# A change to a kernel

A Trainium2 kernel in raw Bass. Each change is traced through the code before it is run; then its result is given, and at the end why.

## The inputs

From the reference program:

~~~python
kernel_name = 'mk_vit_tower_cls_d1_tok_img1024_r4_167cc9'
~~~

The reference program's inputs, by name, type and shape:

~~~text
x: float32 [32, 3, 96, 96]
cls_tok: float32 [1, 1, 256]
L0_tok_W: float32 [768, 256]
L0_tok_b: float32 [256]
L0_tok_cls_token: float32 [1, 1, 256]
L0_tok_pos_emb: float32 [37, 256]
L0_attn_qkv_w: float32 [768, 256]
L0_attn_qkv_b: float32 [768]
L0_attn_o_w: float32 [256, 256]
L0_attn_o_b: float32 [256]
L0_attn_q_norm_w: float32 [16]
L0_attn_q_norm_b: float32 [16]
L0_attn_k_norm_w: float32 [16]
L0_attn_k_norm_b: float32 [16]
L0_ffn_w_gate: int32 [768, 256]
L0_ffn_w_up: int32 [768, 256]
L0_ffn_w_down: int32 [256, 768]
~~~

## The kernel

This version passes the check below. Parts that the changes do not touch are left out, as marked.

~~~python
from contextlib import ExitStack
import concourse.bass as bass
from concourse import mybir
from concourse.alu_op_type import AluOpType as ALU
ACT = mybir.ActivationFunctionType
F32 = mybir.dt.float32
F16 = mybir.dt.float16
I32 = mybir.dt.int32
AX = mybir.AxisListType
P = 128
BANK = 512
IMAGES, CH, SIDE, PATCH = 32, 3, 96, 16
GRID = SIDE // PATCH
EMB = 256
KE = EMB // P
TOK = GRID * GRID + 2
FEAT = CH * PATCH * PATCH
KF = FEAT // P
HALF = PATCH // 2
GI = 3
GT = GI * TOK
NG = -(-IMAGES // GI)
LAST_ROWS = (IMAGES - GI * (NG - 1)) * TOK
XIMG = 16
XROWS = XIMG * GRID
XTILES = IMAGES // XIMG
HEADS, HD = 16, 16
QKV = 3 * EMB
HG = 2
HR = P // HG // HD
PAIR = 2 * TOK
NPAIR = HEADS // 2
HID = 768
MT = HID // P
CG = 3
NCH = NG // CG
LN_EPS = 1e-5
RSQRT_MAGIC = float(0x5F3759DF)
NEWTON_TURNS = 3
NEWTON_OPS = 3 * NEWTON_TURNS + 1
QUANT = 1.0 / 127.0
XSCALE = 2.0 ** 11
HSCALE = 2.0 ** -3
class Group:
    def __init__(self, i, c):
        self.n = 2 * i + c
        self.buf = c % 2
        self.turn = i + c // 2
        self.real = not isinstance(self.n, int) or 0 <= self.n < NG
def positive(n):
    return not isinstance(n, int) or n > 0
def vit_kernel(nc, x, cls_tok, w_emb, b_emb, cls_token, pos_emb, qkv_w, qkv_b, o_w, o_b,
               qn_w, qn_b, kn_w, kn_b, w_gate, w_up, w_down, out):
    with ExitStack() as ctx:
        def sb(name, shape, dt=F32):
            return ctx.enter_context(nc.sbuf_tensor(name, shape, dt))
        def sem(name):
            return ctx.enter_context(nc.semaphore(name))
        ident = sb("ident", [P, P])
        ident16 = sb("ident16", [P, P], F16)
        xrow = sb("xrow", [P, XTILES, CH, PATCH, GRID, PATCH])
        xcut = sb("xcut", [P, CH, 2, GRID, HALF * PATCH])
        xpt = sb("xpt", [P, KF, NG * GI, TOK])
        xs = sb("xs", [P, 2, KF, GT])
        wemb = sb("wemb", [P, CH, 2, EMB])
        wqkv_raw = sb("wqkv_raw", [P, QKV // P, EMB])
# ... lines 67 to 90 left out
        ve_qk = sb("ve_qk", [P, 2 * HEADS])
        rstd_qk = sb("rstd_qk", [P, 2, 2 * HEADS])
        newton = sb("newton", [P, 2 * HEADS])
# ... lines 94 to 103 left out
        h2 = sb("h2", [P, NG, EMB])
# ... lines 105 to 110 left out
        x2hi = sb("x2hi", [P, KE, NG * GT], F16)
        x2lo = sb("x2lo", [P, KE, NG * GT], F16)
        wraw = xrow.rearrange("p t c a w b -> p t (c a w b)")[:, 0].bitcast(I32).rearrange("p (n e) -> p n e", n=3)
        w16 = sb("w16", [P, 3, MT * EMB], F16)
        wgt = sb("wgt", [P, KE, HID], F16)
        wut = sb("wut", [P, KE, HID], F16)
        wdt = sb("wdt", [P, MT, EMB], F16)
        sil = sb("sil", [P, 2, CG * GT])
        hf = sb("hf", [P, 2, CG * GT])
        hhi = sb("hhi", [P, 2, CG * GT], F16)
        hlo = sb("hlo", [P, 2, CG * GT], F16)
        def bank(name):
            return ctx.enter_context(nc.psum_tensor(name, [P, BANK], F32))
        score_ps = ctx.enter_context(nc.psum_tensor("score_ps", [P, HG, BANK], F32))
        spare_ps = ctx.enter_context(nc.psum_tensor("spare_ps", [P, 2, BANK], F32))
        ptq_ps0, ptq_ps1, out_ps, emb_ps = bank("ptq_ps0"), bank("ptq_ps1"), bank("out_ps"), bank("emb_ps")
        x_banks = [score_ps[:, 0], score_ps[:, 1], spare_ps[:, 0], spare_ps[:, 1]]
        x_loaded = [sem(f"x_loaded{t}") for t in range(XTILES)]
        wemb_loaded, wqkv_loaded, wo_loaded = sem("wemb_loaded"), sem("wqkv_loaded"), sem("wo_loaded")
# ... lines 130 to 138 left out
        xs_loaded = [sem(f"xs_loaded{b}") for b in range(2)]
# ... lines 140 to 147 left out
        newton_done = sem("newton_done")
        ve_qk_done, rstd_qk_done, qkn_done, qkt_evac = sem("ve_qk_done"), sem("rstd_qk_done"), sem("qkn_done"), sem("qkt_evac")
        max_done, sub_done, exp_done, sum_done = sem("max_done"), sem("sub_done"), sem("exp_done"), sem("sum_done")
        rsum_done, probs_ready, pt_evac, ot_evac = sem("rsum_done"), sem("probs_ready"), sem("pt_evac"), sem("ot_evac")
        h2_kept = sem("h2_kept")
        h2_ready, stats2_done, mv2_done, ve2_done = sem("h2_ready"), sem("stats2_done"), sem("mv2_done"), sem("ve2_done")
        rstd2_done, xn2_done, x2hi_done, x2lo_done = sem("rstd2_done"), sem("xn2_done"), sem("x2hi_done"), sem("x2lo_done")
        w16_ready, fwt_done, fwt_evac = sem("w16_ready"), sem("fwt_done"), sem("fwt_evac")
        gu_done, silu_done, hf_done = sem("gu_done"), sem("silu_done"), sem("hf_done")
        hhi_done, hlo_done, down_done = sem("hhi_done"), sem("hlo_done"), sem("down_done")
        y_ready, y_stored = sem("y_ready"), sem("y_stored")
        out_rows = out.rearrange("b t e -> (b t) e")
        FW_SETS = MT * KE
        FW_BATCH = 4
        QKT_EVACS = 1 + HR
        XT_WP = 3
        XT_BATCHES = KF * (GRID // XT_WP)
        W_BATCHES = (QKV // P) * KE // 4 + KE * KE // 4
        AHEAD, BEHIND = 2, 2
        steady = (NG - AHEAD - BEHIND) // 2
        def x_bank(n):
            return x_banks[n % 4] if n < XT_BATCHES else x_banks[2 + n % 2]
        def slots(eng, run_slot, before_slot):
            for s in range(-AHEAD, BEHIND):
                before_slot.get(s, lambda: None)()
                run_slot(0, s)
            with eng.Fori(0, steady) as i:
                run_slot(i, BEHIND)
                run_slot(i, BEHIND + 1)
            for s in range(BEHIND + 2 * steady, NG + BEHIND):
                run_slot(0, s)
        def x_turned(n):
            return x_bank(n)[:, 0:XT_WP * XROWS].rearrange("p (wp b hp) -> p wp b hp", wp=XT_WP, b=XIMG)
# ... lines 181 to 186 left out
        def _(sp):
            x_dram = x.rearrange("b c (hp p1) w -> b hp c (p1 w)", p1=PATCH)
            xrow_flat = xrow.rearrange("p t c a w b -> p t c (a w b)")
            def load_x(t):
                for c in range(CH):
                    sp.dma_start(xrow_flat[0:XROWS, t, c], x_dram[t * XIMG:(t + 1) * XIMG, :, c]).then_inc(x_loaded[t], 16)
            load_x(0)
            sp.dma_start(wqkv_raw[:], qkv_w.rearrange("(t p) k -> p t k", p=P)).then_inc(wqkv_loaded, 16)
            sp.dma_start(wo_raw[:], o_w.rearrange("(t p) k -> p t k", p=P)).then_inc(wo_loaded, 16)
            w_dram = w_emb.rearrange("(h p c) e -> p h (c e)", h=2, p=P)
            for hh in range(2):
                sp.dma_start(wemb[:, :, hh, :], w_dram[:, hh].rearrange("p (c e) -> p c e", c=CH)).then_inc(wemb_loaded, 16)
            for n, v in enumerate((qn_w, qn_b, kn_w, kn_b)):
                sp.dma_start(lnp[:, n:n + 1], v.partition_broadcast(P // HD).rearrange("r (d a) -> r d a", a=1)).then_inc(cols_loaded, 16)
            load_x(1)
            sp.wait_ge(xcut_ready, KF)
            for n, w in enumerate((w_gate, w_up)):
                sp.dma_start(wraw[:, n].rearrange("p (t k) -> p t k", t=MT), w.rearrange("(t p) k -> p t k", p=P)).then_inc(ffn_loaded[n], 16)
            sp.dma_start(wraw[:, 2].rearrange("p (t k) -> p t k", t=KE), w_down.rearrange("(t p) k -> p t k", p=P)).then_inc(ffn_loaded[2], 16)
            def move_v(g):
                if not g.real:
                    return
                count = g.n + 1
                sp.wait_ge(v_ready, count)
                sp.wait_ge(v2_free, count)
                for im in range(GI):
                    for hp in range(2):
                        sp.dma_start(v2[hp * TOK:(hp + 1) * TOK, g.buf, im, hp * HD:(hp + 1) * HD], vt[im * TOK:(im + 1) * TOK, g.buf, hp]).then_inc(v_moved[g.buf], 16)
            def slot(i, s):
                move_v(Group(i, s + 1))
            slots(sp, slot, {})
            for g in range(NG):
                sp.wait_ge(y_ready, g + 1)
                rows = GT if g < NG - 1 else LAST_ROWS
                sp.dma_start(out_rows[g * GT:g * GT + rows], h2[0:rows, g]).then_inc(y_stored, 16)
            sp.wait_ge(y_stored, 16 * NG)
        @block.gpsimd
        def _(pool):
            nc.gpsimd.memset(ident[:], 0.0).then_inc(ident_zero, 1)
            pool.wait_ge(ident_zero, 1)
            nc.gpsimd.affine_select(out=ident[:], in_=ident[:], compare_op=ALU.not_equal, fill=1.0, base=0,
                                    pattern=[[-1, P]], channel_multiplier=1).then_inc(ident_ready, 1)
            nc.gpsimd.memset(tok_pos[:], 0.0).then_inc(rows_zeroed, 1)
            nc.gpsimd.memset(xpt.rearrange("p k b t -> p k b t")[:, :, IMAGES:NG * GI, :], 0.0)
            nc.gpsimd.memset(xpt[:, :, 0:IMAGES, 0:2], 0.0).then_inc(xpt_zeroed, 1)
            nc.gpsimd.memset(mhalf[:], -0.5).then_inc(consts_ready, 1)
            nc.gpsimd.memset(qm[:], 0.0).then_inc(qm_zeroed, 1)
            for b in range(2):
                nc.gpsimd.memset(v2[:, b], 0.0).then_inc(v2_free, 1)
            pool.wait_ge(rows_zeroed, 1)
            for im in range(GI):
                r = im * TOK
                pool.dma_start(tok_pos[r + 1:r + TOK], pos_emb).then_inc(rows_loaded, 16)
                pool.dma_start(tok_add[r:r + 1], cls_tok.rearrange("a b e -> (a b) e")).then_inc(rows_loaded, 16)
                pool.dma_start(tok_add[r + 1:r + 2], cls_token.rearrange("a b e -> (a b) e")).then_inc(rows_loaded, 16)
                pool.dma_start(tok_add[r + 2:r + TOK], b_emb.partition_broadcast(TOK - 2)).then_inc(rows_loaded, 16)
            pool.dma_start(bqkv[0:GT], qkv_b.partition_broadcast(GT)).then_inc(rows_loaded, 16)
            pool.dma_start(bo[0:GT], o_b.partition_broadcast(GT)).then_inc(rows_loaded, 16)
            def residual(g):
                if not g.real:
                    return
                pool.wait_ge(h_ready, g.n + 1)
                nc.gpsimd.tensor_tensor(h2[0:GT, g.n], h_emb[0:GT, g.buf], bo[0:GT], ALU.add).then_inc(res_ready, 1)
            def rstd_of_tokens(g):
                if not g.real:
                    return
                pool.wait_ge(ve1_done, g.n + 1)
                nc.gpsimd.tensor_tensor(rstd1[0:GT, g.buf:g.buf + 1], ve1[0:GT, g.buf:g.buf + 1],
                                        mhalf[0:GT], ALU.pow).then_inc(rstd1_done, 1)
            def rstd_of_residual(g):
                if not g.real:
                    return
                pool.wait_ge(ve2_done, g.n + 1)
                nc.gpsimd.tensor_tensor(rstd2[0:GT], ve2[0:GT], mhalf[0:GT], ALU.pow).then_inc(rstd2_done, 1)
            def keep_residual(g):
                if not g.real:
                    return
                pool.wait_ge(h2_ready, g.n + 1)
                nc.gpsimd.tensor_copy(h2[0:GT, g.n], hcur[0:GT]).then_inc(h2_kept, 1)
            def norm_qk(g):
                if not g.real:
                    return
                pool.wait_ge(rstd_qk_done, g.n + 1)
                view = qk[0:GT, g.buf].rearrange("p (h d) -> p h d", d=HD)
                nc.gpsimd.tensor_tensor(view, view, rstd_qk[0:GT, g.buf].unsqueeze(2).to_broadcast([GT, 2 * HEADS, HD]),
                                        ALU.mult).then_inc(qkn_done, 1)
            def norm_probs(g):
                if not g.real:
                    return
                pool.wait_ge(rsum_done, g.n + 1)
                view = prob[0:GT, g.buf].rearrange("p j h k -> p (j h) k")
                nc.gpsimd.tensor_tensor(view, view, rsum[0:GT, g.buf].unsqueeze(2).to_broadcast([GT, HEADS, TOK]),
                                        ALU.mult).then_inc(probs_ready, 1)
            pool.wait_ge(rows_loaded, 16 * (4 * GI + 2))
            def slot(i, s):
                rstd_of_tokens(Group(i, s + 2))
                residual(Group(i, s + 2))
                norm_qk(Group(i, s + 1))
                norm_probs(Group(i, s))
                rstd_of_residual(Group(i, s - 1))
                keep_residual(Group(i, s - 1))
            def cast_ffn_weights():
                for w in range(3):
                    pool.wait_ge(ffn_loaded[w], 16)
                    nc.gpsimd.tensor_copy(w16[:, w], wraw[:, w]).then_inc(w16_ready, 1)
            slots(pool, slot, {1: cast_ffn_weights})
        @block.tensor
        def _(pe):
# ... lines 295 to 333 left out
            def turn_xn1(g):
                if not g.real:
                    return
                pe.wait_ge(xn1_done, g.n + 1)
                for k in range(KE):
                    mm = pe.transpose(emb_ps[:, k * GT:(k + 1) * GT], xn1[0:GT, g.buf, k * P:(k + 1) * P], ident[0:GT, 0:GT])
                mm.then_inc(x1t_done, 1)
# ... lines 341 to 402 left out
            def project_out(g):
                if not g.real:
                    return
                pe.wait_ge(ot_evac, g.n + 1)
                for k in range(KE):
                    mm = pe.matmul(out_ps[0:GT, 0:EMB], ot[:, k], wo[:, k], start=(k == 0), stop=(k == KE - 1))
                mm.then_inc(o_done, 1)
            def turn_xn2(g):
                if not g.real:
                    return
                pe.wait_ge(xn2_done, g.n + 1)
                for k in range(KE):
                    mm = pe.transpose(out_ps[:, k * GT:(k + 1) * GT], xn2[0:GT, k * P:(k + 1) * P], ident[0:GT, 0:GT])
                mm.then_inc(x2t_done, 1)
            def slot(i, s):
                embed(Group(i, s + 2))
                turn_probs(Group(i, s - 1))
                turn_xn2(Group(i, s - 2))
                scores(Group(i, s))
                turn_xn1(Group(i, s + 2))
                attend(Group(i, s - 1))
                turn_qk(Group(i, s + 1))
                project_qkv(Group(i, s + 2))
                project_out(Group(i, s - 1))
            def turn_ffn_weights():
                pe.wait_ge(ident16_ready, 1)
                pe.wait_ge(w16_ready, 3)
                for b in range(3 * FW_SETS // FW_BATCH):
# ... lines 431 to 433 left out
                    if b >= 2:
                        pe.wait_ge(fwt_evac, b - 1)
                    for q in range(FW_BATCH):
                        w, n = divmod(b * FW_BATCH + q, FW_SETS)
                        src = w16[:, w, n * P:(n + 1) * P]
                        mm = pe.transpose(spare_ps[:, b % 2].bitcast(F16)[:, q * P:(q + 1) * P], src, ident16[:])
                    mm.then_inc(fwt_done, 1)
            slots(pe, slot, {0: lambda: turn_x(1), 1: turn_ffn_weights})
            pe.wait_ge(sub_done, NG)
            pe.wait_ge(fwt_evac, 3 * FW_SETS // FW_BATCH)
            pe.wait_ge(x2lo_done, NG)
            pe.wait_ge(pt_evac, 2 * NG)
            acc = (ptq_ps0, ptq_ps1, out_ps)
            def gate_up(c, m, groups):
                T = groups * GT
                n = c * MT + m
                if positive(n - 1):
                    pe.wait_ge(hf_done, n - 1)
                for gate_or_up, w in ((score_ps, wgt), (spare_ps, wut)):
                    step = 0
                    for k in range(KE):
                        for part in (x2hi, x2lo):
                            mm = pe.matmul(gate_or_up[:, m % 2, 0:T], w[:, k, m * P:(m + 1) * P], part[:, k, bass.ds(c * (CG * GT), T)],
                                           start=(step == 0), stop=(step == 2 * KE - 1))
                            step += 1
                mm.then_inc(gu_done, 1)
            def down(c, m, groups):
                pe.wait_ge(hhi_done, c * MT + m + 1)
                pe.wait_ge(hlo_done, c * MT + m + 1)
                if m == 0 and positive(c):
                    pe.wait_ge(y_ready, c * CG)
                for q in range(groups):
                    for part in (hhi, hlo):
                        mm = pe.matmul(acc[q][0:GT, 0:EMB], part[:, m % 2, q * GT:(q + 1) * GT], wdt[:, m],
                                       start=(m == 0 and part is hhi), stop=(m == MT - 1 and part is hlo))
                mm.then_inc(down_done, 1)
            def chunk(c, groups):
                for m in range(MT):
                    gate_up(c, m, groups)
                    if m >= 1:
                        down(c, m - 1, groups)
                down(c, MT - 1, groups)
            chunk(0, CG)
            with pe.Fori(1, NCH) as c:
                chunk(c, CG)
            chunk(NCH, NG - NCH * CG)
        @block.scalar
        def _(act):
            def evac_x(t):
                for n in range(t * XT_BATCHES, (t + 1) * XT_BATCHES, 2):
                    act.wait_ge(xt_done, n + 1)
                    nc.scalar.copy(x_patches(n), x_turned(n)).then_inc(xt_evac_act, 1)
            evac_x(0)
            for m in range(4):
                act.wait_ge(wt_done, m + 1)
                nc.scalar.copy(wqkv[:, m // 2, (m % 2) * 3 * P:(m % 2 + 1) * 3 * P], (ptq_ps0, ptq_ps1)[m % 2][:, 0:3 * P]).then_inc(wt_evac, 1)
            for m in range(4, 6):
                act.wait_ge(wt_done, m + 1)
# ... lines 492 to 497 left out
            def load_xs(g):
                if not g.real:
                    return
                if positive(g.n - 1):
                    act.wait_ge(emb_done, g.n - 1)
                act.dma_start(xs[:, g.buf], xpt.rearrange("p k b t -> p k (b t)")[:, :, bass.ds(g.n * GT, GT)]).then_inc(xs_loaded[g.buf], 16)
# ... lines 504 to 511 left out
            def exponentials(g):
                if not g.real:
                    return
                act.wait_ge(sub_done, g.n + 1)
                view = prob[0:GT, g.buf].rearrange("p j h k -> p (j h k)")
                nc.scalar.activation(view, view, ACT.Exp, scale=float(HD) ** -0.5).then_inc(exp_done, 1)
# ... lines 518 to 524 left out
            def evac_x1t(g):
                if not g.real:
                    return
                act.wait_ge(x1t_done, g.n + 1)
                nc.scalar.copy(x1t[:, g.buf], emb_ps[:, 0:KE * GT].rearrange("p (k t) -> p k t", k=KE)).then_inc(x1t_evac, 1)
# ... lines 530 to 541 left out
            def squares(g):
                if not g.real:
                    return
                act.wait_ge(qk_ready, g.n + 1)
                if positive(g.n):
                    act.wait_ge(ss_done, g.n)
                nc.scalar.activation(sq[0:GT], qk[0:GT, g.buf], ACT.Square).then_inc(sq_done, 1)
            def high_x2(g):
                if not g.real:
                    return
                act.wait_ge(x2t_done, g.n + 1)
                nc.scalar.copy(x2hi[:, :, bass.ds(g.n * GT, GT)], out_ps[:, 0:KE * GT].rearrange("p (k t) -> p k t", k=KE)).then_inc(x2hi_done, 1)
            def slot(i, s):
                evac_pt(Group(i, s - 1))
                high_x2(Group(i, s - 2))
                evac_x1t(Group(i, s + 2))
                exponentials(Group(i, s))
                evac_ot(Group(i, s - 1))
                evac_qkt(Group(i, s + 1))
                load_xs(Group(i, s + 3))
                squares(Group(i, s + 2))
            def evac_later_x():
                evac_x(1)
                act.wait_ge(xt_evac_act, XTILES * XT_BATCHES // 2)
                act.wait_ge(xt_evac_dve, XTILES * XT_BATCHES // 2)
            def evac_ffn_weights():
                for b in range(3 * FW_SETS // FW_BATCH):
                    act.wait_ge(fwt_done, b + 1)
                    w, n = divmod(b * FW_BATCH, FW_SETS)
                    src = spare_ps[:, b % 2].bitcast(F16)[:, 0:FW_BATCH * P]
                    if w < 2:
                        dst = (wgt, wut)[w].rearrange("p k (m c) -> p m k c", c=P)[:, n // KE:(n + FW_BATCH) // KE]
                        nc.scalar.copy(dst, src.rearrange("p (m k c) -> p m k c", k=KE, c=P)).then_inc(fwt_evac, 1)
                    else:
                        for q in range(FW_BATCH):
                            k, m = divmod(n + q, MT)
                            cp = nc.scalar.copy(wdt[:, m, k * P:(k + 1) * P], src[:, q * P:(q + 1) * P])
                        cp.then_inc(fwt_evac, 1)
            load_xs(Group(0, 0))
            slots(act, slot, {0: evac_later_x, 1: evac_ffn_weights})
            def chunk(c, groups):
                T = groups * GT
                for m in range(MT):
                    n = c * MT + m
                    act.wait_ge(gu_done, n + 1)
                    if positive(n - 1):
                        act.wait_ge(hf_done, n - 1)
                    nc.scalar.activation(sil[:, m % 2, 0:T], score_ps[:, m % 2, 0:T], ACT.Silu, scale=QUANT / XSCALE).then_inc(silu_done, 1)
                    act.wait_ge(hf_done, n + 1)
                    if positive(n - 1):
                        act.wait_ge(down_done, n - 1)
                    nc.scalar.copy(hhi[:, m % 2, 0:T], hf[:, m % 2, 0:T]).then_inc(hhi_done, 1)
            chunk(0, CG)
            with act.Fori(1, NCH) as c:
                chunk(c, CG)
            chunk(NCH, NG - NCH * CG)
        @block.vector
        def _(dve):
            dve.wait_ge(ident_ready, 1)
            nc.vector.tensor_copy(ident16[:], ident[:]).then_inc(ident16_ready, 1)
            for p in range(HR):
                cols = ident.rearrange("p (j q d) -> p j q d", q=HR, d=HD)[:, :, p]
                nc.vector.tensor_reduce(par[:, p:p + 1], cols, AX.XY, ALU.add).then_inc(par_ready, 1)
            def cut_and_evac_x(t):
                dve.wait_ge(x_loaded[t], 16 * CH)
# ... lines 607 to 659 left out
            def token_variance(g):
                if not g.real:
                    return
                nc.vector.bn_aggr(mv1[0:GT, g.buf], stats1[0:GT, g.buf]).then_inc(mv1_done, 1)
                dve.wait_ge(mv1_done, g.n + 1)
                nc.vector.tensor_scalar(ve1[0:GT, g.buf:g.buf + 1], mv1[0:GT, g.buf, 1:2], LN_EPS, None, ALU.add).then_inc(ve1_done, 1)
# ... lines 666 to 690 left out
            def residual_variance(g):
                if not g.real:
                    return
                nc.vector.bn_aggr(mv2[0:GT], stats2[0:GT]).then_inc(mv2_done, 1)
                dve.wait_ge(mv2_done, g.n + 1)
                nc.vector.tensor_scalar(ve2[0:GT], mv2[0:GT, 1:2], LN_EPS, XSCALE ** -2, ALU.add, ALU.mult).then_inc(ve2_done, 1)
            def norm_residual(g):
                if not g.real:
                    return
                dve.wait_ge(rstd2_done, g.n + 1)
                nc.vector.tensor_scalar(xn2[0:GT], hcur[0:GT], mv2[0:GT, 0:1], rstd2[0:GT], ALU.subtract, ALU.mult).then_inc(xn2_done, 1)
# ... lines 702 to 712 left out
            def sum_squares(g):
                if not g.real:
                    return
                dve.wait_ge(sq_done, g.n + 1)
                nc.vector.tensor_reduce(ss[0:GT, g.buf], sq[0:GT].rearrange("p (h d) -> p h d", d=HD), AX.X, ALU.add).then_inc(ss_done, 1)
            def variance_qk(g):
                if not g.real:
                    return
                dve.wait_ge(ss_done, g.n + 1)
                nc.vector.tensor_scalar(ve_qk[0:GT], ss[0:GT, g.buf], 1.0 / HD, LN_EPS, ALU.mult, ALU.add).then_inc(ve_qk_done, 1)
            def rstd_heads(g):
                if not g.real:
                    return
                y, half, v = rstd_qk[0:GT, g.buf], newton[0:GT], ve_qk[0:GT]
                base = g.n * NEWTON_OPS
                dve.wait_ge(ve_qk_done, g.n + 1)
                if positive(g.n - 1):
                    dve.wait_ge(qkn_done, g.n - 1)
                nc.vector.tensor_scalar(half.bitcast(I32), v.bitcast(I32), 1, None, ALU.arith_shift_right).then_inc(newton_done, 1)
                dve.wait_ge(newton_done, base + 1)
                nc.vector.tensor_scalar(y.bitcast(I32), half.bitcast(I32), -1.0, RSQRT_MAGIC, ALU.mult, ALU.add).then_inc(newton_done, 1)
                for t in range(NEWTON_TURNS):
                    dve.wait_ge(newton_done, base + 3 * t + 2)
                    nc.vector.scalar_tensor_tensor(out=half, in0=y, scalar=-0.5, in1=y, op0=ALU.mult, op1=ALU.mult).then_inc(newton_done, 1)
                    dve.wait_ge(newton_done, base + 3 * t + 3)
                    nc.vector.tensor_tensor(half, half, v, ALU.mult).then_inc(newton_done, 1)
                    dve.wait_ge(newton_done, base + 3 * t + 4)
                    nc.vector.scalar_tensor_tensor(out=y, in0=half, scalar=1.5, in1=y, op0=ALU.add, op1=ALU.mult)\
                        .then_inc(newton_done if t < NEWTON_TURNS - 1 else rstd_qk_done, 1)
            def low_x2(g):
                if not g.real:
                    return
                dve.wait_ge(x2hi_done, g.n + 1)
                nc.vector.tensor_tensor(x2lo[:, :, bass.ds(g.n * GT, GT)], out_ps[:, 0:KE * GT].rearrange("p (k t) -> p k t", k=KE),
                                        x2hi[:, :, bass.ds(g.n * GT, GT)], ALU.subtract).then_inc(x2lo_done, 1)
            def slot(i, s):
                embedded, attended = Group(i, s + 2), Group(i, s - 1)
                embed_tokens(embedded)
                if embedded.real:
                    dve.wait_ge(stats1_done, embedded.n + 1)
                low_x2(Group(i, s - 2))
                token_variance(embedded)
                rstd_heads(Group(i, s + 1))
                norm_tokens(embedded)
                shift_scores(Group(i, s))
                sum_probs(Group(i, s))
                bias_qkv(embedded)
                add_attention(attended)
                if attended.real:
                    dve.wait_ge(stats2_done, attended.n + 1)
                sum_squares(embedded)
                residual_variance(attended)
                variance_qk(embedded)
                norm_residual(attended)
            slots(dve, slot, {0: lambda: cut_and_evac_x(1)})
            dve.wait_ge(h2_kept, NG)
            acc = (ptq_ps0, ptq_ps1, out_ps)
            def chunk(c, groups):
                T = groups * GT
                for m in range(MT):
                    n = c * MT + m
                    dve.wait_ge(silu_done, n + 1)
                    if positive(n - 1):
                        dve.wait_ge(hhi_done, n - 1)
                    nc.vector.scalar_tensor_tensor(out=hf[:, m % 2, 0:T], in0=spare_ps[:, m % 2, 0:T], scalar=QUANT / XSCALE * HSCALE,
                                                   in1=sil[:, m % 2, 0:T], op0=ALU.mult, op1=ALU.mult).then_inc(hf_done, 1)
                    dve.wait_ge(hhi_done, n + 1)
                    nc.vector.tensor_tensor(hlo[:, m % 2, 0:T], hf[:, m % 2, 0:T], hhi[:, m % 2, 0:T], ALU.subtract).then_inc(hlo_done, 1)
                dve.wait_ge(down_done, (c + 1) * MT)
                for q in range(groups):
                    row = h2[0:GT, c * CG + q]
                    nc.vector.scalar_tensor_tensor(out=row, in0=acc[q][0:GT, 0:EMB], scalar=QUANT / HSCALE,
                                                   in1=row, op0=ALU.mult, op1=ALU.add).then_inc(y_ready, 1)
            chunk(0, CG)
            with dve.Fori(1, NCH) as c:
                chunk(c, CG)
            chunk(NCH, NG - NCH * CG)
_INS = ["x", "cls_tok", "L0_tok_W", "L0_tok_b", "L0_tok_cls_token", "L0_tok_pos_emb", "L0_attn_qkv_w", "L0_attn_qkv_b",
        "L0_attn_o_w", "L0_attn_o_b", "L0_attn_q_norm_w", "L0_attn_q_norm_b", "L0_attn_k_norm_w", "L0_attn_k_norm_b",
        "L0_ffn_w_gate", "L0_ffn_w_up", "L0_ffn_w_down"]
def kernel(**inputs):
# ... lines 794 to 798 left out
    for name in _INS:
        a = _np.ascontiguousarray(inputs[name])
        arrays[f"in_{name}"] = a
        args.append(nc.dram_tensor(f"in_{name}", a.shape, mybir.dt.from_np(a.dtype), kind="ExternalInput").ap())
    args.append(nc.dram_tensor("out_0", (IMAGES, TOK, EMB), F32, kind="ExternalOutput").ap())
# ... lines 804 to 807 left out
~~~

## The check

Each version is built for the chip and then run in the instruction-level simulator with its race detector on. The run must end, and the outputs must be finite and agree with the reference within bounds. A version can fail by a data race, a semaphore race, a deadlock, NaN or inf, wrong values, a read of memory that it has not written, or a refusal by the build. The simulator fills memory that was never written with NaN and refuses most reads of bytes that still belong to an earlier tile. The race detector takes semaphore waits and drains, with what follows from them, as order. Queue order serves between TensorE's matmuls and transposes, except in the row-tile case below; on another engine it does not order a compute instruction's write after an earlier compute instruction's read, whatever the distance. It also counts as data races, when nothing orders them, two engines on one PSUM bank and 32-partition quadrant, reads included; two matmuls from different row tiles of one tiling mode into one bank and quadrant; and two Pool instructions in which different Q7 cores both read or both write the same 16 partitions, the cores being counted from each operand's start partition. A wait on an engine's compute instruction covers its earlier compute instructions. Most reads of SBUF or PSUM bytes last written under another tensor's name are refused, padding included.

## Change 1, to the kernel above

~~~diff
--- before.py
+++ after.py
@@ -32,11 +32,12 @@
 NPAIR = HEADS // 2
 HID = 768
 MT = HID // P
-CG = 3
-NCH = NG // CG
+CG = 2
+NCH = -(-NG // CG)
 LN_EPS = 1e-5
 RSQRT_MAGIC = float(0x5F3759DF)
 NEWTON_TURNS = 3
+FFN_SLOT = 3
 NEWTON_OPS = 3 * NEWTON_TURNS + 1
 QUANT = 1.0 / 127.0
 XSCALE = 2.0 ** 11
@@ -47,6 +48,12 @@
         self.buf = c % 2
         self.turn = i + c // 2
         self.real = not isinstance(self.n, int) or 0 <= self.n < NG
+class Chunk:
+    def __init__(self, i, s):
+        self.n = i + (s - FFN_SLOT) // 2
+        known = isinstance(self.n, int)
+        self.real = not known or 0 <= self.n < NCH
+        self.groups = min(CG, NG - CG * self.n) if known else CG
 def positive(n):
     return not isinstance(n, int) or n > 0
 def vit_kernel(nc, x, cls_tok, w_emb, b_emb, cls_token, pos_emb, qkv_w, qkv_b, o_w, o_b,
@@ -60,7 +67,7 @@
         ident16 = sb("ident16", [P, P], F16)
         xrow = sb("xrow", [P, XTILES, CH, PATCH, GRID, PATCH])
         xcut = sb("xcut", [P, CH, 2, GRID, HALF * PATCH])
-        xpt = sb("xpt", [P, KF, NG * GI, TOK])
+        xpt = sb("xpt", [P, KF, (NG + 1) * GI, TOK])
         xs = sb("xs", [P, 2, KF, GT])
         wemb = sb("wemb", [P, CH, 2, EMB])
         wqkv_raw = sb("wqkv_raw", [P, QKV // P, EMB])
@@ -115,7 +122,8 @@
         wgt = sb("wgt", [P, KE, HID], F16)
         wut = sb("wut", [P, KE, HID], F16)
         wdt = sb("wdt", [P, MT, EMB], F16)
-        sil = sb("sil", [P, 2, CG * GT])
+        th = sb("th", [P, 2, CG * GT])
+        gated = sb("gated", [P, 2, CG * GT])
         hf = sb("hf", [P, 2, CG * GT])
         hhi = sb("hhi", [P, 2, CG * GT], F16)
         hlo = sb("hlo", [P, 2, CG * GT], F16)
@@ -123,6 +131,7 @@
             return ctx.enter_context(nc.psum_tensor(name, [P, BANK], F32))
         score_ps = ctx.enter_context(nc.psum_tensor("score_ps", [P, HG, BANK], F32))
         spare_ps = ctx.enter_context(nc.psum_tensor("spare_ps", [P, 2, BANK], F32))
+        gu_ps, acc_ps = spare_ps[:, 0], spare_ps[:, 1]
         ptq_ps0, ptq_ps1, out_ps, emb_ps = bank("ptq_ps0"), bank("ptq_ps1"), bank("out_ps"), bank("emb_ps")
         x_banks = [score_ps[:, 0], score_ps[:, 1], spare_ps[:, 0], spare_ps[:, 1]]
         x_loaded = [sem(f"x_loaded{t}") for t in range(XTILES)]
@@ -153,9 +162,9 @@
         h2_ready, stats2_done, mv2_done, ve2_done = sem("h2_ready"), sem("stats2_done"), sem("mv2_done"), sem("ve2_done")
         rstd2_done, xn2_done, x2hi_done, x2lo_done = sem("rstd2_done"), sem("xn2_done"), sem("x2hi_done"), sem("x2lo_done")
         w16_ready, fwt_done, fwt_evac = sem("w16_ready"), sem("fwt_done"), sem("fwt_evac")
-        gu_done, silu_done, hf_done = sem("gu_done"), sem("silu_done"), sem("hf_done")
+        gu_free, gu_done, tanh_done, gated_done = sem("gu_free"), sem("gu_done"), sem("tanh_done"), sem("gated_done")
         hhi_done, hlo_done, down_done = sem("hhi_done"), sem("hlo_done"), sem("down_done")
-        y_ready, y_stored = sem("y_ready"), sem("y_stored")
+        acc_free, y_stored = sem("acc_free"), sem("y_stored")
         out_rows = out.rearrange("b t e -> (b t) e")
         FW_SETS = MT * KE
         FW_BATCH = 4
@@ -164,17 +173,17 @@
         XT_BATCHES = KF * (GRID // XT_WP)
         W_BATCHES = (QKV // P) * KE // 4 + KE * KE // 4
         AHEAD, BEHIND = 2, 2
-        steady = (NG - AHEAD - BEHIND) // 2
+        steady = (NG - AHEAD - FFN_SLOT) // 2
         def x_bank(n):
             return x_banks[n % 4] if n < XT_BATCHES else x_banks[2 + n % 2]
         def slots(eng, run_slot, before_slot):
-            for s in range(-AHEAD, BEHIND):
+            for s in range(-AHEAD, FFN_SLOT):
                 before_slot.get(s, lambda: None)()
                 run_slot(0, s)
             with eng.Fori(0, steady) as i:
-                run_slot(i, BEHIND)
-                run_slot(i, BEHIND + 1)
-            for s in range(BEHIND + 2 * steady, NG + BEHIND):
+                run_slot(i, FFN_SLOT)
+                run_slot(i, FFN_SLOT + 1)
+            for s in range(FFN_SLOT + 2 * steady, FFN_SLOT + 2 * NCH):
                 run_slot(0, s)
         def x_turned(n):
             return x_bank(n)[:, 0:XT_WP * XROWS].rearrange("p (wp b hp) -> p wp b hp", wp=XT_WP, b=XIMG)
@@ -215,10 +224,11 @@
             def slot(i, s):
                 move_v(Group(i, s + 1))
             slots(sp, slot, {})
-            for g in range(NG):
-                sp.wait_ge(y_ready, g + 1)
-                rows = GT if g < NG - 1 else LAST_ROWS
-                sp.dma_start(out_rows[g * GT:g * GT + rows], h2[0:rows, g]).then_inc(y_stored, 16)
+            for c in range(NCH):
+                sp.wait_ge(acc_free, c + 2)
+                for g in range(c * CG, min((c + 1) * CG, NG)):
+                    rows = GT if g < NG - 1 else LAST_ROWS
+                    sp.dma_start(out_rows[g * GT:g * GT + rows], h2[0:rows, g]).then_inc(y_stored, 16)
             sp.wait_ge(y_stored, 16 * NG)
         @block.gpsimd
         def _(pool):
@@ -227,7 +237,7 @@
             nc.gpsimd.affine_select(out=ident[:], in_=ident[:], compare_op=ALU.not_equal, fill=1.0, base=0,
                                     pattern=[[-1, P]], channel_multiplier=1).then_inc(ident_ready, 1)
             nc.gpsimd.memset(tok_pos[:], 0.0).then_inc(rows_zeroed, 1)
-            nc.gpsimd.memset(xpt.rearrange("p k b t -> p k b t")[:, :, IMAGES:NG * GI, :], 0.0)
+            nc.gpsimd.memset(xpt[:, :, IMAGES:(NG + 1) * GI, :], 0.0)
             nc.gpsimd.memset(xpt[:, :, 0:IMAGES, 0:2], 0.0).then_inc(xpt_zeroed, 1)
             nc.gpsimd.memset(mhalf[:], -0.5).then_inc(consts_ready, 1)
             nc.gpsimd.memset(qm[:], 0.0).then_inc(qm_zeroed, 1)
@@ -278,12 +288,29 @@
                 nc.gpsimd.tensor_tensor(view, view, rsum[0:GT, g.buf].unsqueeze(2).to_broadcast([GT, HEADS, TOK]),
                                         ALU.mult).then_inc(probs_ready, 1)
             pool.wait_ge(rows_loaded, 16 * (4 * GI + 2))
+            def low_hidden(c, m):
+                if not c.real:
+                    return
+                n, T = c.n * MT + m, c.groups * GT
+                pool.wait_ge(hhi_done, n + 1)
+                nc.gpsimd.tensor_tensor(hlo[:, m % 2, 0:T], hf[:, m % 2, 0:T], hhi[:, m % 2, 0:T], ALU.subtract).then_inc(hlo_done, 1)
             def slot(i, s):
+                c, first = Chunk(i, s), s % 2 == 1
                 rstd_of_tokens(Group(i, s + 2))
                 residual(Group(i, s + 2))
                 norm_qk(Group(i, s + 1))
-                norm_probs(Group(i, s))
-                rstd_of_residual(Group(i, s - 1))
+                if first:
+                    low_hidden(c, 0)
+                    norm_probs(Group(i, s))
+                    low_hidden(c, 1)
+                    rstd_of_residual(Group(i, s - 1))
+                    low_hidden(c, 2)
+                else:
+                    low_hidden(c, 3)
+                    low_hidden(c, 4)
+                    norm_probs(Group(i, s))
+                    low_hidden(c, 5)
+                    rstd_of_residual(Group(i, s - 1))
                 keep_residual(Group(i, s - 1))
             def cast_ffn_weights():
                 for w in range(3):
@@ -414,16 +441,61 @@
                 for k in range(KE):
                     mm = pe.transpose(out_ps[:, k * GT:(k + 1) * GT], xn2[0:GT, k * P:(k + 1) * P], ident[0:GT, 0:GT])
                 mm.then_inc(x2t_done, 1)
+            def gate_up(c, m):
+                if not c.real:
+                    return
+                T = c.groups * GT
+                if m == 0:
+                    pe.wait_ge(x2lo_done, c.n * CG + c.groups)
+                pe.wait_ge(gu_free, c.n * MT + m + 1)
+                for u, w in enumerate((wgt, wut)):
+                    for k in range(KE):
+                        for part in (x2hi, x2lo):
+                            mm = pe.matmul(gu_ps[:, u * T:(u + 1) * T], w[:, k, m * P:(m + 1) * P], part[:, k, bass.ds(c.n * (CG * GT), T)],
+                                           start=(k == 0 and part is x2hi), stop=(k == KE - 1 and part is x2lo))
+                mm.then_inc(gu_done, 1)
+            def down(c, m):
+                if not c.real:
+                    return
+                pe.wait_ge(hhi_done, c.n * MT + m + 1)
+                pe.wait_ge(hlo_done, c.n * MT + m + 1)
+                if m == 0:
+                    pe.wait_ge(acc_free, c.n + 1)
+                for q in range(c.groups):
+                    for part in (hhi, hlo):
+                        mm = pe.matmul(acc_ps[0:GT, q * EMB:(q + 1) * EMB], part[:, m % 2, q * GT:(q + 1) * GT], wdt[:, m],
+                                       start=(m == 0 and q == 0 and part is hhi), stop=(m == MT - 1 and part is hlo), skip_group_check=True)
+                mm.then_inc(down_done, 1)
             def slot(i, s):
+                c, first = Chunk(i, s), s % 2 == 1
                 embed(Group(i, s + 2))
+                if not first:
+                    down(c, 1)
+                    down(c, 2)
+                    gate_up(c, 3)
                 turn_probs(Group(i, s - 1))
                 turn_xn2(Group(i, s - 2))
                 scores(Group(i, s))
+                if first:
+                    gate_up(c, 0)
+                else:
+                    down(c, 3)
+                    gate_up(c, 4)
                 turn_xn1(Group(i, s + 2))
                 attend(Group(i, s - 1))
+                if not first:
+                    gate_up(c, 5)
                 turn_qk(Group(i, s + 1))
                 project_qkv(Group(i, s + 2))
+                if first:
+                    gate_up(c, 1)
+                    down(c, 0)
+                else:
+                    down(c, 4)
+                    down(c, 5)
                 project_out(Group(i, s - 1))
+                if first:
+                    gate_up(c, 2)
             def turn_ffn_weights():
                 pe.wait_ge(ident16_ready, 1)
                 pe.wait_ge(w16_ready, 3)
@@ -439,44 +511,6 @@
                         mm = pe.transpose(spare_ps[:, b % 2].bitcast(F16)[:, q * P:(q + 1) * P], src, ident16[:])
                     mm.then_inc(fwt_done, 1)
             slots(pe, slot, {0: lambda: turn_x(1), 1: turn_ffn_weights})
-            pe.wait_ge(sub_done, NG)
-            pe.wait_ge(fwt_evac, 3 * FW_SETS // FW_BATCH)
-            pe.wait_ge(x2lo_done, NG)
-            pe.wait_ge(pt_evac, 2 * NG)
-            acc = (ptq_ps0, ptq_ps1, out_ps)
-            def gate_up(c, m, groups):
-                T = groups * GT
-                n = c * MT + m
-                if positive(n - 1):
-                    pe.wait_ge(hf_done, n - 1)
-                for gate_or_up, w in ((score_ps, wgt), (spare_ps, wut)):
-                    step = 0
-                    for k in range(KE):
-                        for part in (x2hi, x2lo):
-                            mm = pe.matmul(gate_or_up[:, m % 2, 0:T], w[:, k, m * P:(m + 1) * P], part[:, k, bass.ds(c * (CG * GT), T)],
-                                           start=(step == 0), stop=(step == 2 * KE - 1))
-                            step += 1
-                mm.then_inc(gu_done, 1)
-            def down(c, m, groups):
-                pe.wait_ge(hhi_done, c * MT + m + 1)
-                pe.wait_ge(hlo_done, c * MT + m + 1)
-                if m == 0 and positive(c):
-                    pe.wait_ge(y_ready, c * CG)
-                for q in range(groups):
-                    for part in (hhi, hlo):
-                        mm = pe.matmul(acc[q][0:GT, 0:EMB], part[:, m % 2, q * GT:(q + 1) * GT], wdt[:, m],
-                                       start=(m == 0 and part is hhi), stop=(m == MT - 1 and part is hlo))
-                mm.then_inc(down_done, 1)
-            def chunk(c, groups):
-                for m in range(MT):
-                    gate_up(c, m, groups)
-                    if m >= 1:
-                        down(c, m - 1, groups)
-                down(c, MT - 1, groups)
-            chunk(0, CG)
-            with pe.Fori(1, NCH) as c:
-                chunk(c, CG)
-            chunk(NCH, NG - NCH * CG)
         @block.scalar
         def _(act):
             def evac_x(t):
@@ -551,50 +585,64 @@
                     return
                 act.wait_ge(x2t_done, g.n + 1)
                 nc.scalar.copy(x2hi[:, :, bass.ds(g.n * GT, GT)], out_ps[:, 0:KE * GT].rearrange("p (k t) -> p k t", k=KE)).then_inc(x2hi_done, 1)
+            def tanh_gate(c, m):
+                if not c.real:
+                    return
+                T = c.groups * GT
+                act.wait_ge(gu_done, c.n * MT + m + 1)
+                nc.scalar.activation(th[:, m % 2, 0:T], gu_ps[:, 0:T], ACT.Tanh, scale=0.5 * QUANT / XSCALE).then_inc(tanh_done, 1)
+            def high_hidden(c, m):
+                if not c.real:
+                    return
+                T = c.groups * GT
+                act.wait_ge(gu_free, c.n * MT + m + 2)
+                nc.scalar.copy(hhi[:, m % 2, 0:T], hf[:, m % 2, 0:T]).then_inc(hhi_done, 1)
             def slot(i, s):
+                c, first = Chunk(i, s), s % 2 == 1
+                if not first:
+                    tanh_gate(c, 3)
                 evac_pt(Group(i, s - 1))
                 high_x2(Group(i, s - 2))
+                if not first:
+                    high_hidden(c, 3)
                 evac_x1t(Group(i, s + 2))
+                tanh_gate(c, 0 if first else 4)
                 exponentials(Group(i, s))
+                high_hidden(c, 0 if first else 4)
                 evac_ot(Group(i, s - 1))
+                if not first:
+                    tanh_gate(c, 5)
                 evac_qkt(Group(i, s + 1))
+                if not first:
+                    high_hidden(c, 5)
                 load_xs(Group(i, s + 3))
                 squares(Group(i, s + 2))
+                if first:
+                    tanh_gate(c, 1)
+                    high_hidden(c, 1)
+                    tanh_gate(c, 2)
+                    high_hidden(c, 2)
             def evac_later_x():
                 evac_x(1)
                 act.wait_ge(xt_evac_act, XTILES * XT_BATCHES // 2)
                 act.wait_ge(xt_evac_dve, XTILES * XT_BATCHES // 2)
             def evac_ffn_weights():
-                for b in range(3 * FW_SETS // FW_BATCH):
+                batches = 3 * FW_SETS // FW_BATCH
+                for b in range(batches):
+                    done = {batches - 2: acc_free, batches - 1: gu_free}.get(b, fwt_evac)
                     act.wait_ge(fwt_done, b + 1)
                     w, n = divmod(b * FW_BATCH, FW_SETS)
                     src = spare_ps[:, b % 2].bitcast(F16)[:, 0:FW_BATCH * P]
                     if w < 2:
                         dst = (wgt, wut)[w].rearrange("p k (m c) -> p m k c", c=P)[:, n // KE:(n + FW_BATCH) // KE]
-                        nc.scalar.copy(dst, src.rearrange("p (m k c) -> p m k c", k=KE, c=P)).then_inc(fwt_evac, 1)
+                        nc.scalar.copy(dst, src.rearrange("p (m k c) -> p m k c", k=KE, c=P)).then_inc(done, 1)
                     else:
                         for q in range(FW_BATCH):
                             k, m = divmod(n + q, MT)
                             cp = nc.scalar.copy(wdt[:, m, k * P:(k + 1) * P], src[:, q * P:(q + 1) * P])
-                        cp.then_inc(fwt_evac, 1)
+                        cp.then_inc(done, 1)
             load_xs(Group(0, 0))
             slots(act, slot, {0: evac_later_x, 1: evac_ffn_weights})
-            def chunk(c, groups):
-                T = groups * GT
-                for m in range(MT):
-                    n = c * MT + m
-                    act.wait_ge(gu_done, n + 1)
-                    if positive(n - 1):
-                        act.wait_ge(hf_done, n - 1)
-                    nc.scalar.activation(sil[:, m % 2, 0:T], score_ps[:, m % 2, 0:T], ACT.Silu, scale=QUANT / XSCALE).then_inc(silu_done, 1)
-                    act.wait_ge(hf_done, n + 1)
-                    if positive(n - 1):
-                        act.wait_ge(down_done, n - 1)
-                    nc.scalar.copy(hhi[:, m % 2, 0:T], hf[:, m % 2, 0:T]).then_inc(hhi_done, 1)
-            chunk(0, CG)
-            with act.Fori(1, NCH) as c:
-                chunk(c, CG)
-            chunk(NCH, NG - NCH * CG)
         @block.vector
         def _(dve):
             dve.wait_ge(ident_ready, 1)
@@ -720,73 +768,89 @@
                     return
                 dve.wait_ge(ss_done, g.n + 1)
                 nc.vector.tensor_scalar(ve_qk[0:GT], ss[0:GT, g.buf], 1.0 / HD, LN_EPS, ALU.mult, ALU.add).then_inc(ve_qk_done, 1)
-            def rstd_heads(g):
-                if not g.real:
-                    return
-                y, half, v = rstd_qk[0:GT, g.buf], newton[0:GT], ve_qk[0:GT]
-                base = g.n * NEWTON_OPS
+            def guess_rstd(g):
+                if not g.real:
+                    return
+                y, half = rstd_qk[0:GT, g.buf], newton[0:GT]
                 dve.wait_ge(ve_qk_done, g.n + 1)
                 if positive(g.n - 1):
                     dve.wait_ge(qkn_done, g.n - 1)
-                nc.vector.tensor_scalar(half.bitcast(I32), v.bitcast(I32), 1, None, ALU.arith_shift_right).then_inc(newton_done, 1)
-                dve.wait_ge(newton_done, base + 1)
+                nc.vector.tensor_scalar(half.bitcast(I32), ve_qk[0:GT].bitcast(I32), 1, None, ALU.arith_shift_right).then_inc(newton_done, 1)
+                dve.wait_ge(newton_done, g.n * NEWTON_OPS + 1)
                 nc.vector.tensor_scalar(y.bitcast(I32), half.bitcast(I32), -1.0, RSQRT_MAGIC, ALU.mult, ALU.add).then_inc(newton_done, 1)
-                for t in range(NEWTON_TURNS):
-                    dve.wait_ge(newton_done, base + 3 * t + 2)
-                    nc.vector.scalar_tensor_tensor(out=half, in0=y, scalar=-0.5, in1=y, op0=ALU.mult, op1=ALU.mult).then_inc(newton_done, 1)
-                    dve.wait_ge(newton_done, base + 3 * t + 3)
-                    nc.vector.tensor_tensor(half, half, v, ALU.mult).then_inc(newton_done, 1)
-                    dve.wait_ge(newton_done, base + 3 * t + 4)
-                    nc.vector.scalar_tensor_tensor(out=y, in0=half, scalar=1.5, in1=y, op0=ALU.add, op1=ALU.mult)\
-                        .then_inc(newton_done if t < NEWTON_TURNS - 1 else rstd_qk_done, 1)
+            def newton_turn(g, t):
+                if not g.real:
+                    return
+                y, half = rstd_qk[0:GT, g.buf], newton[0:GT]
+                count = g.n * NEWTON_OPS + 3 * t + 2
+                dve.wait_ge(newton_done, count)
+                nc.vector.scalar_tensor_tensor(out=half, in0=y, scalar=-0.5, in1=y, op0=ALU.mult, op1=ALU.mult).then_inc(newton_done, 1)
+                dve.wait_ge(newton_done, count + 1)
+                nc.vector.tensor_tensor(half, half, ve_qk[0:GT], ALU.mult).then_inc(newton_done, 1)
+                dve.wait_ge(newton_done, count + 2)
+                nc.vector.scalar_tensor_tensor(out=y, in0=half, scalar=1.5, in1=y, op0=ALU.add, op1=ALU.mult)\
+                    .then_inc(newton_done if t < NEWTON_TURNS - 1 else rstd_qk_done, 1)
             def low_x2(g):
                 if not g.real:
                     return
                 dve.wait_ge(x2hi_done, g.n + 1)
                 nc.vector.tensor_tensor(x2lo[:, :, bass.ds(g.n * GT, GT)], out_ps[:, 0:KE * GT].rearrange("p (k t) -> p k t", k=KE),
                                         x2hi[:, :, bass.ds(g.n * GT, GT)], ALU.subtract).then_inc(x2lo_done, 1)
+            def hidden(c, m):
+                if not c.real:
+                    return
+                n, T = c.n * MT + m, c.groups * GT
+                dve.wait_ge(tanh_done, n + 1)
+                nc.vector.scalar_tensor_tensor(out=gated[:, m % 2, 0:T], in0=th[:, m % 2, 0:T], scalar=1.0, in1=gu_ps[:, 0:T],
+                                               op0=ALU.add, op1=ALU.mult).then_inc(gated_done, 1)
+                dve.wait_ge(gated_done, n + 1)
+                nc.vector.scalar_tensor_tensor(out=hf[:, m % 2, 0:T], in0=gu_ps[:, T:2 * T], scalar=0.5 * (QUANT / XSCALE) ** 2 * HSCALE,
+                                               in1=gated[:, m % 2, 0:T], op0=ALU.mult, op1=ALU.mult).then_inc(gu_free, 1)
+            def add_ffn(c):
+                if not c.real:
+                    return
+                dve.wait_ge(down_done, (c.n + 1) * MT)
+                dve.wait_ge(h2_kept, c.n * CG + c.groups)
+                for q in range(c.groups):
+                    row = h2[0:GT, c.n * CG + q]
+                    y = nc.vector.scalar_tensor_tensor(out=row, in0=acc_ps[0:GT, q * EMB:(q + 1) * EMB], scalar=QUANT / HSCALE,
+                                                       in1=row, op0=ALU.mult, op1=ALU.add)
+                y.then_inc(acc_free, 1)
             def slot(i, s):
                 embedded, attended = Group(i, s + 2), Group(i, s - 1)
+                c, first = Chunk(i, s), s % 2 == 1
                 embed_tokens(embedded)
                 if embedded.real:
                     dve.wait_ge(stats1_done, embedded.n + 1)
                 low_x2(Group(i, s - 2))
                 token_variance(embedded)
-                rstd_heads(Group(i, s + 1))
+                newton_turn(Group(i, s + 1), 1)
                 norm_tokens(embedded)
+                if not first:
+                    hidden(c, 3)
+                newton_turn(Group(i, s + 1), 2)
                 shift_scores(Group(i, s))
+                hidden(c, 0 if first else 4)
                 sum_probs(Group(i, s))
+                if not first:
+                    hidden(c, 5)
                 bias_qkv(embedded)
+                if first:
+                    hidden(c, 1)
                 add_attention(attended)
                 if attended.real:
                     dve.wait_ge(stats2_done, attended.n + 1)
                 sum_squares(embedded)
                 residual_variance(attended)
                 variance_qk(embedded)
+                guess_rstd(embedded)
+                newton_turn(embedded, 0)
                 norm_residual(attended)
+                if first:
+                    hidden(c, 2)
+                else:
+                    add_ffn(c)
             slots(dve, slot, {0: lambda: cut_and_evac_x(1)})
-            dve.wait_ge(h2_kept, NG)
-            acc = (ptq_ps0, ptq_ps1, out_ps)
-            def chunk(c, groups):
-                T = groups * GT
-                for m in range(MT):
-                    n = c * MT + m
-                    dve.wait_ge(silu_done, n + 1)
-                    if positive(n - 1):
-                        dve.wait_ge(hhi_done, n - 1)
-                    nc.vector.scalar_tensor_tensor(out=hf[:, m % 2, 0:T], in0=spare_ps[:, m % 2, 0:T], scalar=QUANT / XSCALE * HSCALE,
-                                                   in1=sil[:, m % 2, 0:T], op0=ALU.mult, op1=ALU.mult).then_inc(hf_done, 1)
-                    dve.wait_ge(hhi_done, n + 1)
-                    nc.vector.tensor_tensor(hlo[:, m % 2, 0:T], hf[:, m % 2, 0:T], hhi[:, m % 2, 0:T], ALU.subtract).then_inc(hlo_done, 1)
-                dve.wait_ge(down_done, (c + 1) * MT)
-                for q in range(groups):
-                    row = h2[0:GT, c * CG + q]
-                    nc.vector.scalar_tensor_tensor(out=row, in0=acc[q][0:GT, 0:EMB], scalar=QUANT / HSCALE,
-                                                   in1=row, op0=ALU.mult, op1=ALU.add).then_inc(y_ready, 1)
-            chunk(0, CG)
-            with dve.Fori(1, NCH) as c:
-                chunk(c, CG)
-            chunk(NCH, NG - NCH * CG)
 _INS = ["x", "cls_tok", "L0_tok_W", "L0_tok_b", "L0_tok_cls_token", "L0_tok_pos_emb", "L0_attn_qkv_w", "L0_attn_qkv_b",
         "L0_attn_o_w", "L0_attn_o_b", "L0_attn_q_norm_w", "L0_attn_q_norm_b", "L0_attn_k_norm_w", "L0_attn_k_norm_b",
         "L0_ffn_w_gate", "L0_ffn_w_up", "L0_ffn_w_down"]
~~~

### Trace

1. Hunks in order.
- Constants: `CG` 3→2, `NCH` = ceil(11/2) = 6, `FFN_SLOT` = 3; NG = 11, GT = 114, MT = 6.
- `Chunk`: `n = i + (s-3)//2`, `groups` 2, or 1 for chunk 5.
- `xpt` grows to 36 images; memset widened.
- `sil` replaced by `th`, `gated`; `gu_ps` = spare bank 0, `acc_ps` = spare bank 1.
- New semaphores `gu_free`, `tanh_done`, `gated_done`, `acc_free`; `silu_done`, `hf_done`, `y_ready` gone.
- `slots`: prologue s = -2..2, `steady` = 3, tail s = 9..14.
- SP stores per chunk on `acc_free`.
- Pool `low_hidden` writes `hlo`.
- PE `gate_up`, `down` inside slots; old tail and its four waits removed.
- ACT `tanh_gate`, `high_hidden`; the last two weight batches increment `acc_free`, `gu_free`.
- DVE: Newton split up, `hidden`, `add_ffn`.

2. Loop shape. The Fori runs effective slots 3..8, with c passed as 3..7 for groups, `g.n = 2i + c`. Largest group in the loop: `load_xs(Group(i, s+3))`, i = 2, s = 4: n = 11, and `real` is true for a register. It waits `emb_done >= 10` and reads `xpt` tokens 1254..1367; the new extent is 36·38 = 1368, memset for images 32..35. In bounds and written. `xs_loaded[1]` gains one increment after the last use of that buffer (group 9, covered by `emb_done >= 10`). Parity: s odd is `first`; chunks 0..2 in the loop, 3..5 in slots 9..14.

3. Weight evacuation against the new banks. Batches = 36/4 = 9. Batch b reads `spare_ps[:, b % 2]`. Batch 7 (bank 1, `acc_ps`) increments `acc_free`; batch 8 (bank 0, `gu_ps`) increments `gu_free`. PE waits `fwt_evac >= b-1`, at most 7 for b = 8; batches 0..6 give 7. Met. `gate_up(0,0)` waits `gu_free >= 1`, covering all ACT copies into `wgt`, `wut`, `wdt`. The removed `fwt_evac` wait is replaced.

4. PSUM shapes and flags. T = 228, `gu_ps` uses 456 ≤ 512 columns. The up group's `start` clears the bank's bits after the gate group has finished accumulating; data stays. `acc_ps` uses 2·256 = 512 columns, `start` only at m = 0, q = 0, `hhi`. The Trainium skill, PSUM — Partial Sum Buffer, states that `first_mm` on the first matmul of a bank only, with disjoint columns, lets the later group overwrite first. q = 1 finds clear bits, overwrites, then adds. Correct sums. Each DVE op has one PSUM input; Pool touches SBUF only.

5. Arithmetic. silu(a) = 0.5·a·(1+tanh(a/2)), a = g·QUANT/XSCALE. `gated` = (th+1)·g; `hf` = u·0.5·(QUANT/XSCALE)²·HSCALE·gated. Equal to the old product, in fp32.

6. `gu_ps` sharing. ACT tanh n → `tanh_done` → DVE reads → `gu_free` = n+2 → `gate_up(n+1)` waits n+2. One engine on the bank at a time. `th` rewrite at n follows `gu_done` n+1, after `gu_free` n+1, after `hidden(n-1)`, which covers the read at n-2. `gated` likewise, through the same chain into `tanh_done`.

7. `hhi[m%2]` rewrite. Does `high_hidden(n)` follow `down(n-2)` (PE read) and `low_hidden(n-2)` (Pool read)? It waits `gu_free >= n+2`, hence follows `gate_up(n)` completion. PE order: first slot gu0, gu1, d0, gu2; second slot d1, d2, gu3, d3, gu4, gu5, d4, d5. gu2 after d0, gu3 after d1, gu4 after d2, gu5 after d3, next gu0 after d4, next gu1 after d5. Each `down(n-2)` waits `hlo_done >= n-1` and precedes gu n, so completion of gu n covers it. The same chain closes `hf` (written by `hidden(n)` after `gu_done` n+1) and `hlo` (written after `hhi_done` n+1).

8. `acc_ps` and stores. `down(c,0)` waits `acc_free >= c+1`, i.e. `add_ffn(c-1)`. `add_ffn(c)` waits `down_done >= 6(c+1)` and `h2_kept >= 2c+groups`; SP waits c+2, reached by the last row of `add_ffn(c)`. Final value 7 = 5+2.

9. Newton split. Counts: guess gives base+1, +2; turn 0 waits base+2..+4, turn 1 base+5..+7, turn 2 base+8..+10, total 9+1 = 10 increments of `newton_done` (2+3+3+2), matching `NEWTON_OPS`. Rewrite of `ve_qk` by `variance_qk(g+1)` against the read in turn 2 of g: the wait `newton_done >= base+10` follows that read. `half` rewrite by `guess_rstd(g+1)` against turn 2's last op, which increments `rstd_qk_done`: `ve_qk_done` wait covers earlier DVE instructions. `y` rewrite waits `qkn_done >= g.n-1`, from Pool slot s-1 for g = s+2. Available.

10. Cycles, first slot (s = 3). `gate_up(0,0)` needs `x2lo_done >= 2`: `low_x2(1)` early in DVE slot 3, after `high_x2(1)`, after `turn_xn2(1)`, which precedes it on PE. ACT: evac_x1t(5) precedes `tanh_gate(0)` and needs `turn_xn1(5)`, issued after gu0, which needs nothing later on ACT. Pool `low_hidden(0)` needs `high_hidden(0)` ← `exponentials(3)` ← `shift_scores`, ← `hidden(0)` ← tanh 0. `turn_qk(4)` needs `norm_qk(4)`, before `low_hidden(0)` on Pool, after turn 2. `hidden(1)` needs tanh 1, after `squares(5)` ← `bias_qkv(5)`, which precedes `hidden(1)`. d0 needs `hlo_done` 1. `add_attention` ← `project_out` follows. `norm_residual(2)` needs `rstd_of_residual(2)`, behind `low_hidden(1)` ← `high_hidden(1)` ← `hidden(1)`, earlier. `hidden(2)` ← tanh 2 ← gu2 ← `gu_free` 3. `low_hidden(2)` follows. No cycle.

11. Cycles, second slot (s = 4). d1, d2 need slot-3 work only. `hidden(3)` follows `low_x2(2)`, which needs `high_x2(2)`, behind tanh 3 and `evac_pt(3)`; PE gu3 then `turn_probs(3)`, `turn_xn2(2)`. `high_hidden(3)` ← `hidden(3)` ← `norm_tokens`; fine. d3 needs `low_hidden(3)`, behind `norm_qk(5)` ← turn 2, after `hidden(3)`. gu4, then `turn_xn1(6)` feeds `evac_x1t`, then tanh 4; `hidden(4)` follows `shift_scores`. gu5 needs `hidden(4)`; tanh 5 follows `evac_ot(3)` ← `attend(3)`, before gu5. `hidden(5)` precedes `bias_qkv`; `evac_qkt(5)` ← `turn_qk`, then `high_hidden(5)`. d5 needs `low_hidden(5)`, behind `norm_probs(4)` ← `sum_probs(4)`, before `hidden(5)`. `add_ffn(0)` needs `h2_kept >= 2`, given in slot 2. No cycle.

12. Tail. Chunk 5 (slots 13, 14): `x2lo_done >= 11` from slot 12, T = 114, columns 1140..1253 of 1254; `h2_kept >= 11` from slot 11.

13. Left out: the waits of `embed`, `scores`, `turn_probs`, `attend`, `turn_qk`, `project_qkv` and their bank choices, and `turn_x`'s use of spare banks; steps 10–11 take their data dependences only. SBUF grows by 6·3·38·4 = 2736 B in `xpt` and shrinks in the hidden buffers (8208 → 7296 B); the total cannot be formed.

14. Weighing. No fault appears in the printed lines. The riskiest new access is the `hhi` rewrite with its `down_done` wait removed, closed by `act.wait_ge(gu_free, c.n * MT + m + 2)` together with the PE order of step 7. Remaining risk lies in unseen waits, register use in the longer loop body and the `acc_ps` group check. The forecast is a pass.

Verdict before the run: it passes the check (chance of passing: 62 in 100).

### Result

The version failed with a semaphore race.

~~~text
SemaphoreRace: The program ends on core 0 but no engine of the core is ordered after these semaphore increments. Wait for each on core 0 before the program ends (a plain Pool drain also waits for Pool's own DMAs):
  semaphore $130 xs_loaded1: Activation (I-1848) (incremented it to 96)
~~~

## Trying a fix

The message says that the Activation DMA which raises `xs_loaded1` to 96 has nothing ordered after it at program end. `load_xs(Group(0, 0))` and the prologue load groups 0 to 5. The loop now starts at `FFN_SLOT` = 3 and still turns three times, so `load_xs(Group(i, s + 3))` loads groups 6 to 11; formerly it ended at 10. A register `g.n` makes `real` true. Buffer 1 gets groups 1, 3, 5, 7, 9 and 11: six loads, 96. Group 11 is never embedded, so no engine waits for that count. Step 2 saw the extra increment but not that it stays unawaited. A repair can await it, or shorten the loop. A wait after Activation's slots leaves the loop and widened `xpt` as they are; buffer 0 ends with group 10, which is embedded.

~~~diff
--- before.py
+++ after.py
@@ -644,4 +644,5 @@
             load_xs(Group(0, 0))
             slots(act, slot, {0: evac_later_x, 1: evac_ffn_weights})
+            act.wait_ge(xs_loaded[1], 16 * (NG // 2 + 1))
         @block.vector
         def _(dve):
~~~

The new wait asks for 16 * (11 // 2 + 1) = 96, exactly what six loads give, so it is met and orders Activation after the last transfer. It stands behind all of Activation's work, and the load's own wait for `emb_done` 10 is met by group 9, so no cycle arises. No buffer or semaphore is added. The message lists one increment only; what remains is wrong values that this report hid. Chance of passing: 88 in 100.

The patched version passed the check.

The run confirms that nothing else in the check hid behind this report; the patched version was not run on a chip. The added wait cures the fault: Activation is ordered after the last transfer before the program ends. It gives up nothing of the change, but Activation stays until a load that nobody uses has landed. Shortening the loop by one turn was not tried. The lines of `embed` are left out, so that nothing else waits for the count of 96 rests on the message and on the slot bounds.

## Why change 1 failed

The deciding rule comes from the message: some engine must be ordered after every DMA's semaphore increment before the program ends. The wait for the full count is a real order: the Trainium skill, DMA: Bandwidth & Descriptors, states that the full increment means the data has landed. Before the change, the surplus group fell in the tail, where its number is a plain integer and `real` skips it.

No printed line reads the surplus data.

The trace in hindsight. Step 2 reached the place and closed it too early: "`xs_loaded[1]` gains one increment after the last use of that buffer (group 9, covered by `emb_done >= 10`)". It tested the source bounds and the overwrite of `xs`, and assumed that a surplus increment needs no waiter. The printed code showed the gap: in the failing version the ScalarE block ends at `slots(act, slot, ...)` with no wait, while SP's closing `sp.wait_ge(y_stored, 16 * NG)` showed the form needed.

Also in step 2, "c passed as 3..7" is wrong: c runs from s − 2 = 1 to s + 3 = 7. Step 14's "No fault appears in the printed lines" is false.

To carry over. When the bounds of a pipelined loop shift so that a prefetch DMA runs for a group past the end, count the final value of its semaphore and find the wait, or another order, that follows that last increment before the program ends; padding the source buffer settles only the read.
